# Graph mixing layer, then shared expert and top-two routed experts

A Trainium2 kernel in raw Bass, and a series of changes to it. Each change is traced through the code, then its result is given.

The kernel runs 16 batches through a software pipeline of steps, in which up to five batches stand at different stages: normalisation and adjacency transposes, projection and gating, residual add, router logits, and placement of rows for the experts. Rows are scattered into per-expert regions of a DRAM buffer; afterwards 80 blocks of 256 rows are read back, passed through the expert matrices as high and low float16 halves, and stored to `ys` for gathering. A shared expert covers every batch, and its first six batches are started around the end of the steps. PE computes into eight PSUM banks, ACT and DVE evacuate them, the sync queue moves most data, and Pool scatters and gathers. Ordering between engines comes from explicit semaphores, most of which count stages per batch or block, with `_even` and `_odd` pairs for double-buffered DMA transfers.

## The inputs

The reference program's inputs, by name, type and shape:

~~~text
x: float32 [16, 512, 128]
adj: float32 [16, 512, 512]
L0_gnn_W_t: float32 [128, 128]
L0_gnn_b_t: float32 [128]
L0_gnn_W_h: float32 [128, 128]
L0_gnn_theta: float32 [128, 128]
L0_ffn_Wr: float32 [128, 8]
L0_ffn_W1s: float32 [128, 512]
L0_ffn_b1s: float32 [512]
L0_ffn_W2s: float32 [512, 128]
L0_ffn_b2s: float32 [128]
L0_ffn_W1p: float32 [8, 128, 512]
L0_ffn_b1p: float32 [8, 512]
L0_ffn_W2p: float32 [8, 512, 128]
L0_ffn_b2p: float32 [8, 128]
~~~

## The kernel

This version passes the check below. Parts that the changes do not touch are left out, as marked.

~~~python
from contextlib import ExitStack
import concourse.bass as bass
from concourse import mybir
ALU = mybir.AluOpType
ACT = mybir.ActivationFunctionType
AX = mybir.AxisListType
F32 = mybir.dt.float32
F16 = mybir.dt.float16
I32 = mybir.dt.int32
P = 128
WS = 64.0
BLK = 256
GROUP_BATCHES = (10, 6)
GROUPS = len(GROUP_BATCHES)
RING = 11
AHEAD = 6
EARLY = 6
ACC = 4
BIG = 1.0e30
LN_EPS, DEG_EPS = 1e-5, 1e-6
HET = 5
MIX_HOM, MIX_OUT, MIX_ELU, MIX_X2, MIX_STATS, MIX = 4, 5, 6, 7, 8, 9
R_MASK, R_GAP, R_RANK_READ, R_IDX, ROUTE = 12, 13, 16, 19, 22
def build(nc, x, adj, W_t, b_t, W_h, theta, Wr, W1s, b1s, W2s, b2s, W1p, b1p, W2p, b2p, out):
    NB, S, D = x.shape
    T = S // P
    F = W1s.shape[1]
    FC = F // P
    E = Wr.shape[1]
    assert D == P and S == 512 and F == 512 and E == 8 and NB == sum(GROUP_BATCHES) and NB % 2 == EARLY % 2 == 0
    FIRST = [sum(GROUP_BATCHES[:g]) for g in range(GROUPS + 1)]
    REG = NB * S + BLK
    NBLKS = [(2 * n * S - E) // BLK + E for n in GROUP_BATCHES]
    NBLKS = [n + n % 2 for n in NBLKS]
    BLK0 = [sum(NBLKS[:g]) for g in range(GROUPS + 1)]
    NK, MOST = sum(NBLKS), max(NBLKS)
    BG = max(GROUP_BATCHES)
    PADROW = E * REG
    MAXB = BG * S // BLK
    rows = nc.dram_tensor("expert_rows", (PADROW + BLK, 2 * D), F16, kind="Internal").ap()
    ys = [nc.dram_tensor(f"expert_out{g}", (NBLKS[g] * BLK, D), F32, kind="Internal").ap() for g in range(GROUPS)]
    xc_dram = nc.dram_tensor("xn2_t", (NB * P, 2 * S), F16, kind="Internal").ap()
    with ExitStack() as ctx:
        def sb(name, shape, dt=F32):
            return ctx.enter_context(nc.sbuf_tensor(name, shape, dt))
        def sem(name):
            return ctx.enter_context(nc.semaphore(name))
        def sem2(name):
            return [sem(name + "_even"), sem(name + "_odd")]
        ps = ctx.enter_context(nc.psum_tensor("ps", [P, 8, 512], F32))
# ... lines 51 to 165 left out
        TABLES = 11
        def back(half, par, n):
            q = (par - n) % 2
            h = half + (par - n - q) // 2
            return 2 * h + q, h, q
        def known(b):
            return isinstance(b, int)
        def parts(b):
            return [not (known(b) and not 0 <= b - n < NB) for n in range(5)]
        def steps(eng, body):
            for half in (0, 1):
                body(half)
            with eng.Fori(2, NB // 2 - 1) as half:
                body(half)
            for half in range(NB // 2 - 1, NB // 2 + 2):
                body(half)
        def adds(i):
            half = GROUP_BATCHES[0] // 2
            if i < half:
                return range(2 * i, 2 * i + 2)
            return range(i + half, i + half + 1 if i < NB - EARLY - 1 else NB)
        CUTS = {0: (0, 1), 1: (2, 3), 2: (4,), NB - 1: (5,), NB: (6,), NB + 1: (7, 8)}
        def cut_in(step):
            return CUTS.get(step, ()) if known(step) else ()
        def cut_order(n):
            return (n - 1) % (E + 1)
        block = ctx.enter_context(nc.Block())
        @block.sync
        def _(sp):
            def x_load(b, turn, p):
                if not (known(b) and b < 2):
                    sp.wait_ge(xn_done, b - 1)
                sp.dma_start(xin[:, p], x[bass.ds(b, 1)].rearrange("a (t p) d -> p (a t) d", p=P)).then_inc(x_in[p], 16)
            def adj_load(b, turn, p):
                if not (known(b) and b < 2):
                    sp.wait_ge(adj_turned, T * (b - 1))
                    sp.wait_ge(deg_done, b - 1)
                sp.dma_start(adj_sb[:, p], adj[bass.ds(b, 1)].rearrange("a (t p) m -> p (a t) m", p=P)).then_inc(adj_in[p], 16)
            def residual_load(b, turn, p):
                if not (known(b) and b < 2):
                    sp.wait_ge(xn2_done, b - 1)
                    sp.sem_inc(x2_read, 1)
                    sp.wait_ge(x2_saved[p], 16 * turn)
                sp.dma_start(x2[:, p], x[bass.ds(b, 1)].rearrange("a (t p) d -> p (a t) d", p=P)).then_inc(res_in[p], 16)
            def x2_save(b, turn, p):
                sp.wait_ge(mix, MIX * b + MIX_X2)
                sp.dma_start(x2_all[:, bass.ds(b, 1), :], x2[:, p].rearrange("p t d -> p (t d)")).then_inc(x2_saved[p], 16)
            def xc_save(b, turn, p):
                sp.wait_ge(xc_out, b + 1)
                sp.dma_start(xc_dram[bass.ds(b * P, P), :], xc[:, p].rearrange("p h s -> p (h s)")).then_inc(xc_saved[p], 16)
            def keep_save(b, turn, p):
                sp.wait_ge(route, ROUTE * (b + 1))
                sp.dma_start(keep[:, bass.ds(b, 1), :], kp[:, p]).then_inc(keep_saved[p], 16)
            def body(half):
# ... lines 220 to 240 left out
            def xc_in(b):
                sp.wait_ge(xc_saved[b % 2], 16 * (b // 2 + 1))
                if b >= 2:
                    sp.wait_ge(sh_up, FC * (b - 1))
                sp.dma_start(xcb[:, b % 2].rearrange("p h s -> p (h s)"), xc_dram[b * P:(b + 1) * P, :]).then_inc(xcb_in[b % 2], 16)
            def weights_load(n):
                e, q = cut_order(n), n % 2
                if n >= 2:
                    sp.wait_ge(w_low, n - 1)
                u, d = (W1p[e], W2p[e]) if e < E else (W1s, W2s)
                sp.dma_start(w_stage[:, q, 0, :], u).then_inc(w_in[q], 16)
                sp.dma_start(w_stage[:, q, 1, :].rearrange("p (c d) -> p c d", c=FC), d.rearrange("(c p) d -> p c d", p=P)).then_inc(w_in[q], 16)
            x_load(0, 0, 0)
            adj_load(0, 0, 0)
            for src, dst in ((W_t, w_gnn[:, 0:D]), (W_h, w_gnn[:, D:2 * D]), (theta, w_gnn[:, 2 * D:3 * D]), (Wr, wr_f[:])):
                sp.dma_start(dst, src).then_inc(const_in, 16)
            sp.dma_start(bt_row[:], b_t.rearrange("(a d) -> a d", a=1)).then_inc(const_in, 16)
            for n in cut_in(0):
                weights_load(n)
            steps(sp, body)
            sp.wait_ge(pad_rows, 1)
            for e in range(E):
                row = sp.value_load(tab_pad[0:1, e:e + 1], min_val=0, max_val=PADROW - BLK)
                sp.dma_start(rows[bass.ds(row, BLK), :].rearrange("(s p) c -> p s c", p=P), zeros16[:]).then_inc(pad_zeroed, 16)
            sp.wait_ge(tables, TABLES * GROUPS + 2)
            sp.wait_ge(pad_zeroed, 16 * E)
            sp.wait_ge(empty_zeroed, 16)
            for q in range(2):
                sp.wait_ge(scattered[q], 16 * 2 * T * NB // 2)
            def block_in(k, q, first):
                row = sp.value_load(tab_row[0:1, bass.ds(k, 1)], min_val=0, max_val=PADROW)
                if not first:
                    sp.wait_ge(rows_turned, k - 1)
                sp.dma_start(rows_sb[:, q], rows[bass.ds(row, BLK), :].rearrange("(s p) c -> p s c", p=P)).then_inc(rows_in[q], 16)
            def block_out(g, n, q):
                sp.wait_ge(y_done, BLK0[g] + n + 1)
                sp.dma_start(ys[g][bass.ds(n * BLK, BLK), :].rearrange("(s p) d -> p s d", p=P), y_sb[:, q]).then_inc(y_saved[q], 16)
            for k in range(AHEAD):
                block_in(k, k % 2, k < 2)
# ... lines 280 to 290 left out
            def out_to(b):
                sp.wait_ge(sh_add, 2 * T * (b + 1))
                sp.dma_start(out[b].rearrange("(t p) d -> p t d", p=P), acc[:, b % ACC].rearrange("p (t d) -> p t d", d=D)
                             ).then_inc(out_saved[b % ACC], 16)
# ... lines 295 to 305 left out
        def _(pool):
            pool.memset(zeros16[:], 0.0).then_inc(const_made, 1)
            pool.memset(b1_rows[:], 0.0).then_inc(const_made, 1)
            pool.wait_ge(const_made, 2)
            pool.dma_start(b1_rows[0:E * FC, :], b1p.rearrange("e (c p) -> (e c) p", p=P)).then_inc(bias_in, 16)
            pool.dma_start(b1_rows[E * FC:(E + 1) * FC, :], b1s.rearrange("(c p) -> c p", p=P)).then_inc(bias_in, 16)
            pool.dma_start(b2[:], b2p.rearrange("(a e) d -> a e d", a=1).to_broadcast([P, E, D])).then_inc(bias_in, 16)
            pool.dma_start(b2s_bc[:], b2s.rearrange("(a d) -> a d", a=1).to_broadcast([P, D])).then_inc(bias_in, 16)
            pool.dma_start(rows[PADROW:PADROW + BLK, :].rearrange("(s p) c -> p s c", p=P), zeros16[:]).then_inc(empty_zeroed, 16)
            pool.memset(ident[:], 0.0).then_inc(const_made, 1)
            pool.memset(before[:], 1.0).then_inc(const_made, 1)
            pool.memset(ones16[:], 1.0).then_inc(const_made, 1)
            pool.memset(mhalf[:], -0.5).then_inc(const_made, 1)
            pool.memset(eps[:, :, 0:1], LN_EPS).then_inc(const_made, 1)
            pool.memset(eps[:, :, 1:2], DEG_EPS).then_inc(const_made, 1)
            pool.iota(iota_e[:], [[0, T], [1, E]], base=0, channel_multiplier=0, allow_small_or_imprecise_dtypes=True).then_inc(const_made, 1)
            pool.wait_ge(const_made, 9)
            pool.affine_select(out=ident[:], in_=ident[:], compare_op=ALU.not_equal, fill=1.0, base=0,
# ... lines 324 to 326 left out
            pool.wait_ge(const_made, 11)
            pool.tensor_copy(ident16[:], ident[:]).then_inc(const_made, 1)
            pool.iota(blk_iota[:], [[1, MOST]], base=0, channel_multiplier=0, allow_small_or_imprecise_dtypes=True).then_inc(const_made, 1)
            pool.iota(cap_iota[:], [[BLK, MAXB]], base=0, channel_multiplier=0, allow_small_or_imprecise_dtypes=True).then_inc(const_made, 1)
            pool.iota(reg_base[:], [[REG, E]], base=0, channel_multiplier=0, allow_small_or_imprecise_dtypes=True).then_inc(const_made, 1)
            pool.memset(prefix[:], 0.0).then_inc(const_made, 1)
            pool.memset(lower[:], 0.0).then_inc(const_made, 1)
# ... lines 334 to 345 left out
            def rsqrt2(half, par):
                b, turn, p = back(half, par, 2)
                pool.wait_ge(mix, MIX * (b + 1))
                pool.tensor_tensor(pw2[:], mv2[:, p, :, 1], eps[:, :, 0], ALU.add).then_inc(eps2, 1)
                pool.wait_ge(eps2, b + 1)
                pool.tensor_tensor(rs2[:, p], pw2[:], mhalf[:, :, 0], ALU.pow).then_inc(rsq2, 1)
            def scatter(half, par):
                b, turn, p = back(half, par, 4)
                pool.wait_ge(low_done, b + 1)
                pool.wait_ge(high_done, b + 1)
                pool.wait_ge(route, ROUTE * b + R_IDX)
                pool.sem_inc(rows_go, 1)
                for j in range(2 * T):
# ... lines 359 to 364 left out
                        scatter(half, par)
                    if s0:
                        rsqrt1(half, par)
                    if s2:
                        rsqrt2(half, par)
            steps(pool, body)
            for g in range(GROUPS):
                pool.wait_ge(indices, 3 * (g + 1))
                for q in range(2):
                    pool.wait_ge(y_saved[q], 16 * BLK0[g + 1] // 2)
                for b in range(FIRST[g], FIRST[g + 1]):
                    r = b % RING
                    if b >= RING:
                        pool.wait_ge(sh_add, 2 * T * (b - RING + 1))
                    for j in range(2 * T):
                        n = (b - FIRST[g]) * 2 * T + j
                        pool.indirect_dma_start(yg[:, r, j], None, ys[g],
                                                bass.IndirectOffsetOnAxis(ap=y_idx[:, g, n:n + 1], axis=0)).then_inc(gathered[r], 16)
        @block.scalar
        def _(act):
            def adj_to_sbuf(half, par, j):
                b, turn, p = back(half, par, 1)
                act.wait_ge(adj_turned, T * b + j + 1)
                if j == 0 and not (known(b) and b < 1):
                    act.wait_ge(hom_done, b)
                act.activation(adj_t[:, j], ps[:, j % 2], ACT.Copy).then_inc(adj_out, 1)
# ... lines 391 to 397 left out
            def xn_to_sbuf(half, par):
                b, turn, p = back(half, par, 1)
                act.wait_ge(xn_turned, b + 1)
                if not (known(b) and b < 1):
                    act.wait_ge(proj_done, T * b)
                act.activation(xn_t[:], ps[:, 2], ACT.Copy).then_inc(xn_out, 1)
# ... lines 404 to 424 left out
            def gap(half, par):
                b, turn, p = back(half, par, 4)
                act.wait_ge(route, ROUTE * b + R_GAP)
                act.activation(r_exp[:], r_gap[:], ACT.Exp, scale=1.0 / WS).then_inc(gap_exp, 1)
            def elu_floor(half, par):
                b, turn, p = back(half, par, 2)
                act.wait_ge(mix, MIX * b + MIX_OUT)
                act.activation(mix_m[:], mix_o[:], ACT.Relu, scale=-1.0).then_inc(elu_min, 1)
            def elu(half, par):
                b, turn, p = back(half, par, 2)
                act.wait_ge(elu_min, b + 1)
                act.activation(mix_e[:], mix_m[:], ACT.Exp, scale=-1.0).then_inc(elu_exp, 1)
            def xc_to_sbuf(half, par):
                b, turn, p = back(half, par, 3)
                act.wait_ge(xc_turned, b + 1)
                if not (known(b) and b < 2):
                    act.wait_ge(xc_saved[p], 16 * turn)
                act.activation(xc[:, p].rearrange("p h s -> p (h s)"), ps[:, 6].bitcast(F16), ACT.Copy).then_inc(xc_out, 1)
            def shared_gelu(b, q, first):
                for c in range(FC):
                    act.wait_ge(sh_up, FC * b + c + 1)
                    if c == 0 and not first:
                        act.wait_ge(sh_split, b - 1)
                        act.wait_ge(sh_down, b - 1)
                    act.activation(h_sb[:, q, c], ps[:, c], ACT.Gelu, bias=b1[:, E * FC + c:E * FC + c + 1], scale=1.0 / WS)
                    act.activation(h_hi[:, q, c], ps[:, c], ACT.Gelu, bias=b1[:, E * FC + c:E * FC + c + 1],
                                   scale=1.0 / WS).then_inc(sh_h, 1)
            def cut_high(n):
                e, q = cut_order(n), n % 2
                act.wait_ge(w_in[q], 32 * (n // 2 + 1))
                act.activation(w1[:, e, 0, :], w_stage[:, q, 0, :], ACT.Copy, scale=WS)
                act.activation(w2[:, e, :, 0], w_stage[:, q, 1, :].rearrange("p (c d) -> p c d", c=FC), ACT.Copy, scale=WS).then_inc(w_high, 1)
            def body(half):
                for par in range(2):
# ... lines 459 to 463 left out
                        degrees(half, par)
                    if s3:
                        high(half, par)
                    if s1:
                        adj_to_sbuf(half, par, 0)
                        adj_to_sbuf(half, par, 1)
                        xn_to_sbuf(half, par)
                    if s3:
                        xc_to_sbuf(half, par)
                    if known(b) and b == NB + 2:
                        act.wait_ge(b1_out, 1)
                        act.wait_ge(adj_turned, T * NB)
                        shared_gelu(0, 0, True)
                    if s1:
                        adj_to_sbuf(half, par, 2)
                    if s2:
                        elu_floor(half, par)
                    if s1:
                        adj_to_sbuf(half, par, 3)
                    if s2:
                        elu(half, par)
                    if s1:
                        messages(half, par, (0, 1, 2, 3))
                    for n in cut_in(b):
                        cut_high(n)
                    if known(b) and b == 0:
                        act.wait_ge(b1_turned, 1)
                        act.activation(b1[:], ps[:, 6, 0:(E + 1) * FC], ACT.Copy).then_inc(b1_out, 1)
                    if known(b) and b == NB + 3:
                        shared_gelu(1, 1, True)
            steps(act, body)
            for b in range(2, EARLY):
                shared_gelu(b, b % 2, b < 2)
            act.wait_ge(tables, TABLES * GROUPS + 2)
            act.wait_ge(sh_split, EARLY)
            def gelu(k, q, first):
                e = act.value_load(tab_e[0:1, bass.ds(k, 1)], min_val=0, max_val=E - 1)
                if not first:
                    act.wait_ge(split_done, k - 1)
                for c in range(FC):
# ... lines 504 to 507 left out
                    if c % 2:
                        last.then_inc(h_done, 1)
            def xb_to_sbuf(k, q, first):
                act.wait_ge(rows_turned, k + 1)
                if not first:
                    act.wait_ge(up_done, 2 * (k - 1))
                act.activation(xb[:, q].rearrange("p h s -> p (h s)"), ps[:, 6 + q].bitcast(F16)[:, 0:2 * BLK], ACT.Copy).then_inc(xb_out, 1)
# ... lines 515 to 530 left out
        def _(dve):
# ... lines 532 to 540 left out
            def normalise2_tile(half, par, t):
                b, turn, p = back(half, par, 3)
                if t == 0:
                    dve.wait_ge(rsq2, b + 1)
                    if not (known(b) and b < 1):
                        dve.wait_ge(high_done, b)
                last = dve.tensor_scalar(xn2[:, t], x2[:, p, t], mv2[:, p, t, 0:1], rs2[:, p, t:t + 1], ALU.subtract, ALU.mult)
                if t == T - 1:
                    last.then_inc(xn2_done, 1)
            def low(half, par):
                b, turn, p = back(half, par, 3)
                dve.wait_ge(high_done, b + 1)
                dve.tensor_tensor(xr[:, p, :, 1, :], xn2[:], xr[:, p, :, 0, :], ALU.subtract).then_inc(low_done, 1)
# ... lines 554 to 559 left out
            def first_stats_ready(half, par):
                b = back(half, par, 0)[0]
                dve.wait_ge(stats1, 2 * b + 1)
                if not (known(b) and b < 2):
                    dve.wait_ge(eps1, b - 1)
            def first_variances(half, par):
                b, turn, p = back(half, par, 0)
                for t in range(T):
                    last = dve.bn_aggr(mvd[:, p, t, 0:2], stats[:, t])
                last.then_inc(stats1, 1)
            def het_tile(half, par, t):
                b, turn, p = back(half, par, 1)
                dve.wait_ge(th_done, T * b + t + 1)
                dve.scalar_tensor_tensor(out=het[:, t], in0=th[:, t], scalar=1.0, in1=ps[:, 3 + t % 2, D:2 * D],
                                         op0=ALU.subtract, op1=ALU.mult).then_inc(het_done, 1)
            def gate_of(half, par):
                dve.tensor_scalar(gate[:], th[:], 0.5, 0.5, ALU.mult, ALU.add).then_inc(het_done, 1)
# ... lines 577 to 586 left out
            def elu_max(half, par):
                b = back(half, par, 2)[0]
                dve.wait_ge(elu_exp, b + 1)
                dve.scalar_tensor_tensor(out=mix_o[:], in0=mix_e[:], scalar=-1.0, in1=mix_o[:], op0=ALU.add, op1=ALU.max).then_inc(mix, 1)
            def residual(half, par):
                b, turn, p = back(half, par, 2)
                dve.wait_ge(res_in[p], 16 * (turn + 1))
                dve.wait_ge(mix, MIX * b + MIX_ELU)
                dve.tensor_tensor(x2[:, p], x2[:, p], mix_o[:], ALU.add).then_inc(mix, 1)
# ... lines 596 to 603 left out
            def second_stats_ready(half, par):
                b = back(half, par, 2)[0]
                dve.wait_ge(mix, MIX * b + MIX_STATS)
                if not (known(b) and b < 2):
                    dve.wait_ge(eps2, b - 1)
            def second_variances(half, par):
                b, turn, p = back(half, par, 2)
                for t in range(T):
                    last = dve.bn_aggr(mv2[:, p, t], stats2[:, t])
                last.then_inc(mix, 1)
            def choose(half, par, s1, s2, s3):
# ... lines 615 to 618 left out
                def less(logit, top, n):
                    dve.wait_ge(route, r + n)
                    dve.tensor_tensor(r_ne[:], logit, r_top[:, top].unsqueeze(2).to_broadcast([P, T, E]), ALU.is_lt).then_inc(route, 1)
                def candidates(n):
                    dve.wait_ge(route, r + n)
                    dve.scalar_tensor_tensor(out=r_cand[:], in0=r_ne[:], scalar=64.0, in1=iota_e[:], op0=ALU.mult, op1=ALU.add).then_inc(route, 1)
                def least(n):
                    dve.wait_ge(route, r + n)
                    dve.tensor_reduce(r_idx[:], r_cand[:], AX.X, ALU.min).then_inc(route, 1)
                def one_hot(k, n):
                    dve.wait_ge(route, r + n)
                    dve.tensor_tensor(hot[k], iota_e[:], r_idx[:].unsqueeze(2).to_broadcast([P, T, E]), ALU.is_equal).then_inc(route, 1)
# ... lines 631 to 643 left out
                if s3:
                    dve.wait_ge(route, r + 5)
                    dve.scalar_tensor_tensor(out=r_l2[:], in0=hot[0], scalar=-BIG, in1=lg, op0=ALU.mult, op1=ALU.add).then_inc(route, 1)
                if s2:
                    residual(half, par)
# ... lines 649 to 684 left out
            def place(half, par, s1, s3, s4):
# ... lines 686 to 698 left out
                if s4:
                    dve.wait_ge(route, r + 16)
                    dve.tensor_tensor(r_prod[:].rearrange("p (k t) e -> p k (t e)", k=2), hot2,
                                      r_pos[:].rearrange("p t e -> p (t e)").unsqueeze(1).to_broadcast([P, 2, T * E]), ALU.mult).then_inc(route, 1)
                if s1:
                    normalise_tile(half, par, 3)
                if s4:
                    dve.wait_ge(route, r + 17)
                    dve.tensor_reduce(pos, r_prod[:], AX.X, ALU.add).then_inc(route, 1)
                    if not (known(b) and b < 2):
                        dve.wait_ge(scattered[p], 16 * 2 * T * turn)
                    dve.wait_ge(route, r + R_IDX - 1)
                    dve.tensor_copy(idx[:, p], pos).then_inc(route, 1)
                    dve.wait_ge(gap_exp, b + 1)
                    dve.tensor_scalar(r_sum[:], r_exp[:], 1.0, WS, ALU.add, ALU.mult).then_inc(route, 1)
                    dve.wait_ge(route, r + 20)
                    dve.reciprocal(w[:, 0:T], r_sum[:]).then_inc(route, 1)
                if s3:
                    normalise2_tile(half, par, 0)
                    normalise2_tile(half, par, 1)
                if s4:
                    dve.wait_ge(route, r + 21)
                    dve.tensor_tensor(w[:, T:2 * T], w[:, 0:T], r_exp[:], ALU.mult).then_inc(route, 1)
                if s3:
                    normalise2_tile(half, par, 2)
                    normalise2_tile(half, par, 3)
            def shared_split(b):
                q = b % 2
                dve.wait_ge(sh_h, FC * (b + 1))
                if b >= 2:
                    dve.wait_ge(sh_down, b - 1)
                dve.tensor_tensor(h_lo[:, q], h_sb[:, q], h_hi[:, q], ALU.subtract).then_inc(sh_split, 1)
            def shared_out(b):
                dve.wait_ge(sh_down, b + 1)
                if b < EARLY:
                    dve.wait_ge(x2_saved[b % 2], 16 * (b // 2 + 1))
                dve.scalar_tensor_tensor(out=x2_all[:, b], in0=ps[:, 4 + b % 2], scalar=1.0 / WS, in1=x2_all[:, b],
                                         op0=ALU.mult, op1=ALU.add).then_inc(sh_comb, 1)
            def cut_low(n):
                e, q = cut_order(n), n % 2
                dve.wait_ge(w_high, n + 1)
                dve.scalar_tensor_tensor(out=w1[:, e, 1, :], in0=w_stage[:, q, 0, :], scalar=WS, in1=w1[:, e, 0, :],
                                         op0=ALU.mult, op1=ALU.subtract)
                dve.scalar_tensor_tensor(out=w2[:, e, :, 1], in0=w_stage[:, q, 1, :].rearrange("p (c d) -> p c d", c=FC), scalar=WS,
                                         in1=w2[:, e, :, 0], op0=ALU.mult, op1=ALU.subtract).then_inc(w_low, 1)
            def body(half):
                for par in range(2):
# ... lines 746 to 751 left out
                    if s3:
                        low(half, par)
                    if s0:
                        first_variances(half, par)
                    if s2:
                        combine(half, par)
                    choose(half, par, s1, s2, s3)
                    for n in cut_in(b):
                        cut_low(n)
                    if known(b) and b == NB + 3:
                        shared_split(0)
                    if known(b) and b == 0:
                        cut_router_weights()
            def cut_router_weights():
                dve.wait_ge(const_in, 16 * 5)
                dve.wait_ge(bias_in, 16 * 4)
                dve.tensor_scalar(wr16[:, 0], wr_f[:], WS, None, ALU.mult).then_inc(setup_v, 1)
                dve.tensor_tensor(b2[:], b2[:], b2s_bc[:].unsqueeze(1).to_broadcast([P, E, D]), ALU.add).then_inc(setup_v, 1)
                dve.wait_ge(setup_v, 1)
                dve.scalar_tensor_tensor(out=wr16[:, 1], in0=wr_f[:], scalar=WS, in1=wr16[:, 0], op0=ALU.mult, op1=ALU.subtract).then_inc(setup_v, 1)
                dve.wait_ge(setup_v, 3)
                dve.tensor_scalar(b2[:], b2[:], WS, None, ALU.mult).then_inc(setup_v, 1)
            dve.wait_ge(const_in, 16 * 5)
            dve.tensor_copy(bt16[:, 0], bt_row[:]).then_inc(bt_cut, 1)
# ... lines 776 to 778 left out
            def make_tables(g):
                m = TABLES * g
                own, n = [BLK0[g], BLK0[g + 1]], NBLKS[g]
                t_past, t_eraw, t_used, t_off, t_row, numbers = (t[:, 0:n] for t in (t_past_all, t_eraw_all, t_used_all, t_off_all, t_row_all, blk_iota))
                dve.tensor_tensor(t_cmp[:], cap_iota[:].unsqueeze(1).to_broadcast([P, E, MAXB]),
                                  t_cnt[:, g].unsqueeze(2).to_broadcast([P, E, MAXB]), ALU.is_lt).then_inc(tables, 1)
                dve.wait_ge(tables, m + 1)
                dve.tensor_reduce(t_nblk[:], t_cmp[:], AX.X, ALU.add).then_inc(tables, 1)
                dve.wait_ge(tables, m + 2)
                dve.tensor_tensor(t_low[:], lower[:], t_nblk[:].unsqueeze(1).to_broadcast([P, E, E]), ALU.mult).then_inc(tables, 1)
                dve.wait_ge(tables, m + 3)
                dve.tensor_reduce(t_start[:], t_low[:], AX.X, ALU.add).then_inc(tables, 1)
                dve.wait_ge(tables, m + 4)
                dve.tensor_tensor(t_end[:], t_start[:], t_nblk[:], ALU.add)
                dve.scalar_tensor_tensor(out=t_delta[:, g], in0=t_start[:], scalar=float(BLK), in1=t_first[:, g], op0=ALU.mult, op1=ALU.subtract).then_inc(tables, 1)
                dve.wait_ge(tables, m + 5)
                dve.tensor_tensor(t_past, t_end[:].unsqueeze(1).to_broadcast([P, n, E]),
                                  numbers.unsqueeze(2).to_broadcast([P, n, E]), ALU.is_le).then_inc(tables, 1)
                dve.wait_ge(tables, m + 6)
                dve.tensor_reduce(t_eraw, t_past, AX.X, ALU.add).then_inc(tables, 1)
                dve.wait_ge(tables, m + 7)
                dve.tensor_scalar(t_used, t_eraw, float(E), None, ALU.is_lt)
                dve.tensor_scalar(t_ef[:, own[0]:own[1]], t_eraw, float(E - 1), None, ALU.min)
                dve.tensor_tensor(t_past, t_eraw.unsqueeze(2).to_broadcast([P, n, E]),
                                  iota_e[:, 0, :].unsqueeze(1).to_broadcast([P, n, E]), ALU.is_equal)
                dve.tensor_scalar(t_row, numbers, float(BLK), float(-PADROW), ALU.mult, ALU.add).then_inc(tables, 1)
                dve.wait_ge(tables, m + 8)
                dve.tensor_tensor(t_past, t_past, t_delta[:, g].unsqueeze(1).to_broadcast([P, n, E]), ALU.mult)
                dve.tensor_tensor(t_row, t_row, t_used, ALU.mult).then_inc(tables, 1)
                dve.wait_ge(tables, m + 9)
                dve.tensor_reduce(t_off, t_past, AX.X, ALU.add).then_inc(tables, 1)
                dve.wait_ge(tables, m + 10)
                dve.scalar_tensor_tensor(out=tab_row[:, own[0]:own[1]], in0=t_row, scalar=float(PADROW), in1=t_off,
                                         op0=ALU.add, op1=ALU.subtract).then_inc(tables, 1)
            def make_indices(g):
                n = GROUP_BATCHES[g]
                y_prod, y_off = y_prod_all[:, 0:n * 2 * T], y_off_all[:, 0:n * 2 * T]
                dve.tensor_tensor(y_prod.rearrange("p (b k) e -> p b k e", b=n),
                                  keep[:, FIRST[g]:FIRST[g + 1], 0:2 * T * E].rearrange("p b (k e) -> p b k e", e=E),
                                  t_delta[:, g].unsqueeze(1).unsqueeze(1).to_broadcast([P, n, 2 * T, E]), ALU.mult).then_inc(indices, 1)
                dve.wait_ge(indices, 3 * g + 1)
                dve.tensor_reduce(y_off, y_prod, AX.X, ALU.add).then_inc(indices, 1)
# ... lines 821 to 823 left out
            def add_up(b):
# ... lines 825 to 832 left out
                for k in range(2):
                    if k == 1:
                        dve.wait_ge(sh_add, 2 * T * b + T)
                    for t in range(T):
                        a = total[:, t * D:(t + 1) * D]
                        dve.scalar_tensor_tensor(out=a, in0=yg[:, r, k * T + t], scalar=wb[:, q, k * T + t:k * T + t + 1],
                                                 in1=a if k else x2_all[:, b, t * D:(t + 1) * D],
                                                 op0=ALU.mult, op1=ALU.add).then_inc(sh_add, 1)
            for q in range(2):
                dve.wait_ge(keep_saved[q], 16 * NB // 2)
# ... lines 843 to 849 left out
            dve.wait_ge(count_done, 1)
            dve.tensor_copy(t_cnt[:].rearrange("p g e -> p (g e)"), ps[:, 7, 128:128 + GROUPS * E]).then_inc(counted, 1)
            for g in range(GROUPS):
                dve.wait_ge(counted, 4 + g)
                dve.tensor_tensor(t_first[:, g + 1], t_first[:, g], t_cnt[:, g], ALU.add).then_inc(counted, 1)
            dve.wait_ge(counted, 4 + GROUPS)
            dve.tensor_copy(tab_pad[:], t_first[:, GROUPS]).then_inc(pad_rows, 1)
            for g in range(GROUPS):
                make_tables(g)
                shared_split(1 + g)
                shared_out(g)
            dve.tensor_copy(tab_e[:], t_ef[:, 0:NK])
            dve.scalar_tensor_tensor(out=t_pair[:], in0=t_ef[:, 1:NK + 3], scalar=float(E), in1=t_ef[:, 0:NK + 2], op0=ALU.mult, op1=ALU.add).then_inc(tables, 1)
            dve.wait_ge(tables, TABLES * GROUPS + 1)
            dve.scalar_tensor_tensor(out=tab_four[:], in0=t_pair[:, 2:NK + 2], scalar=float(E * E), in1=t_pair[:, 0:NK],
                                     op0=ALU.mult, op1=ALU.add).then_inc(tables, 1)
            for q in range(2):
                dve.wait_ge(x2_saved[q], 16 * NB // 2)
            for b in range(1 + GROUPS, EARLY):
                shared_split(b)
                shared_out(b - 1)
            shared_out(EARLY - 1)
            for g in range(GROUPS):
                make_indices(g)
            dve.wait_ge(sh_down, EARLY)
            def split(k, q, first):
                dve.wait_ge(h_done, 2 * (k + 1))
                if not first:
                    dve.wait_ge(down_done, k - 1)
                dve.tensor_copy(h_hi[:, q, :, 0:BLK], h_sb[:, q, :, 0:BLK]).then_inc(split_hi, 1)
                dve.wait_ge(split_hi, k + 1)
                dve.tensor_tensor(h_lo[:, q, :, 0:BLK], h_sb[:, q, :, 0:BLK], h_hi[:, q, :, 0:BLK], ALU.subtract).then_inc(split_done, 1)
            def y_to_sbuf(k, turn, q, first):
                e = dve.value_load(tab_e[0:1, bass.ds(k, 1)], min_val=0, max_val=E - 1)
                dve.wait_ge(down_done, k + 1)
                if not first:
                    dve.wait_ge(y_saved[q], 16 * turn)
                o = ps[:, 4 + q].rearrange("p (s h d) -> p s h d", s=2, h=2)
                dve.tensor_tensor(y_half[:, q], o[:, :, 1], b2[:, bass.ds(e, 1), :].to_broadcast([P, 2, D]), ALU.add).then_inc(y_part, 1)
# ... lines 889 to 913 left out
        def _(pe):
            def turn_adj(half, par, n, j):
                b, turn, p = back(half, par, n)
                if j == 0:
                    pe.wait_ge(adj_in[p], 16 * (turn + 1))
                if not (known(b) and b == 0 and j < 2):
                    pe.wait_ge(adj_out, T * b + j - 1)
                for t in range(T):
                    last = pe.transpose(ps[:, j % 2, t * P:(t + 1) * P], adj_sb[:, p, t, j * P:(j + 1) * P], ident[:])
                last.then_inc(adj_turned, 1)
            def turn_xn(half, par):
                b, turn, p = back(half, par, 1)
# ... lines 926 to 931 left out
            def turn_xc(half, par):
                b, turn, p = back(half, par, 3)
                pe.wait_ge(low_done, b + 1)
                if known(b) and b == 0:
                    pe.wait_ge(b1_out, 1)
                else:
                    pe.wait_ge(xc_out, b)
# ... lines 939 to 942 left out
            def project(half, par, tiles):
                b, turn, p = back(half, par, 1)
                pe.wait_ge(xn_out, b + 1)
                for t in tiles:
# ... lines 947 to 951 left out
                    pe.matmul(ps[:, 3 + t % 2, 0:D], ones16[0:1, :], bt16[:, 0], start=False, stop=False)
                    pe.matmul(ps[:, 3 + t % 2, 0:D], ones16[0:1, :], bt16[:, 1], start=False, stop=True).then_inc(proj_done, 1)
            def logits(half, par):
                b, turn, p = back(half, par, 3)
# ... lines 956 to 958 left out
                else:
                    pe.wait_ge(route, ROUTE * (b - 1) + R_RANK_READ)
                for t in range(T):
                    o = ps[:, 7, t * E:(t + 1) * E]
# ... lines 963 to 978 left out
            def rank(half, par):
                b, turn, p = back(half, par, 3)
                pe.wait_ge(route, ROUTE * b + R_MASK)
                def o(t):
                    return ps[:, 7, 64 + t * E:64 + T * E]
                pe.matmul(o(0), before[:], r_mask[:, p].rearrange("p t e -> p (t e)"), start=True, stop=False)
                for t in range(T - 1):
                    for u in range(t + 1, T):
                        pe.matmul(ps[:, 7, 64 + u * E:64 + (u + 1) * E], ones16[:], r_mask[:, p, t], start=False, stop=False)
                for u in range(T):
                    last = pe.matmul(ps[:, 7, 64 + u * E:64 + (u + 1) * E], ones16[:], prefix[:, p], start=False, stop=(u == T - 1))
                last.then_inc(rank_done, 1)
            def body(half):
                for par in range(2):
# ... lines 993 to 1006 left out
                        project(half, par, (0, 1))
                    if s0:
                        turn_adj(half, par, 0, 0)
                    if s1:
                        project(half, par, (2, 3))
                    if s0:
                        turn_adj(half, par, 0, 1)
                    if s3:
                        rank(half, par)
                    if known(b) and b == 0:
                        pe.wait_ge(bias_in, 16 * 4)
                        pe.transpose(ps[:, 6, 0:P], b1_rows[:], ident[:]).then_inc(b1_turned, 1)
                    if known(b) and b == NB + 1:
                        pe.wait_ge(w_low, 1)
                        shared_up(0, 0, 0, True)
                    if known(b) and b == NB + 2:
                        shared_up(1, 1, 0, False)
            def shared_up(b, q, turn, first):
                pe.wait_ge(xcb_in[q], 16 * (turn + 1))
                for c in range(FC):
                    if not first:
                        pe.wait_ge(sh_h, FC * (b - 1) + c + 1)
                    hi, lo = (w1[:, E, h, c * P:(c + 1) * P] for h in range(2))
                    pe.matmul(ps[:, c], hi, xcb[:, q, 0], start=True, stop=False)
                    pe.matmul(ps[:, c], hi, xcb[:, q, 1], start=False, stop=False)
                    pe.matmul(ps[:, c], lo, xcb[:, q, 0], start=False, stop=True).then_inc(sh_up, 1)
            def shared_down(b, q, first):
                pe.wait_ge(sh_split, b + 1)
                if not first:
                    pe.wait_ge(sh_comb, b - 1)
                for t in range(T):
                    o = ps[:, 4 + q, t * D:(t + 1) * D]
                    for c in range(FC):
                        hh, hl = h_hi[:, q, c, t * P:(t + 1) * P], h_lo[:, q, c, t * P:(t + 1) * P]
                        pe.matmul(o, hh, w2[:, E, c, 0], start=(c == 0), stop=False)
                        pe.matmul(o, hh, w2[:, E, c, 1], start=False, stop=False)
                        last = pe.matmul(o, hl, w2[:, E, c, 0], start=False, stop=(c == FC - 1))
                last.then_inc(sh_down, 1)
            pe.wait_ge(const_made, 12)
            pe.wait_ge(const_in, 16 * 5)
            pe.wait_ge(bt_cut, 2)
            steps(pe, body)
            pe.wait_ge(counted, 3)
            last = pe.matmul(ps[:, 7, 128:128 + GROUPS * E], ones16[:], t_own[:].rearrange("p g e -> p (g e)"), start=True, stop=True)
            last.then_inc(count_done, 1)
            for b in range(EARLY):
                shared_down(b, b % 2, b < 2)
                if b + 2 < EARLY:
                    shared_up(b + 2, b % 2, b // 2 + 1, False)
            pe.wait_ge(tables, TABLES * GROUPS + 2)
            pe.wait_ge(w_low, E + 1)
            pe.wait_ge(sh_h, FC * EARLY)
            pe.wait_ge(sh_comb, EARLY)
            def expert(k):
                return pe.value_load(tab_e[0:1, bass.ds(k, 1)], min_val=0, max_val=E - 1)
            def turn_rows(k, turn, q, first):
                pe.wait_ge(rows_in[q], 16 * (turn + 1))
                if not first:
# ... lines 1065 to 1069 left out
                last.then_inc(rows_turned, 1)
            def up(e, k, q, first):
                pe.wait_ge(xb_out, k + 1)
                if not first:
                    pe.wait_ge(h_done, 2 * (k - 1))
                for c in range(FC):
# ... lines 1076 to 1080 left out
                    if c % 2:
                        last.then_inc(up_done, 1)
            def down(e, k, q, first):
                pe.wait_ge(split_done, k + 1)
                if not first:
# ... lines 1086 to 1127 left out
_INS = ['x', 'adj', 'L0_gnn_W_t', 'L0_gnn_b_t', 'L0_gnn_W_h', 'L0_gnn_theta', 'L0_ffn_Wr', 'L0_ffn_W1s', 'L0_ffn_b1s',
        'L0_ffn_W2s', 'L0_ffn_b2s', 'L0_ffn_W1p', 'L0_ffn_b1p', 'L0_ffn_W2p', 'L0_ffn_b2p']
_OUTS = [((16, 512, 128), 'float32')]
def kernel(**inputs):
# ... lines 1132 to 1137 left out
    for name in _INS:
        a = _np.ascontiguousarray(inputs[name])
        arrays[f"in_{name}_dram"] = a
        args.append(nc.dram_tensor(f"in_{name}_dram", a.shape, _mybir.dt.from_np(a.dtype), kind="ExternalInput").ap())
    for i, (shape, dtype) in enumerate(_OUTS):
        dt = _mybir.dt.from_np(_np.dtype(dtype))
        args.append(nc.dram_tensor(f"out_{i}_dram", shape, dt, kind="ExternalOutput").ap())
# ... lines 1145 to 1149 left out
~~~

## The check

Each version is built for the chip and then run in the instruction-level simulator with its race detector on. The run must end, and the outputs must be finite and agree with the reference within bounds. A version can fail by a data race (a PSUM bank conflict among them), a semaphore race, a deadlock, NaN or inf, wrong values, a read of memory that it has not written, or a refusal by the build. The simulator fills memory that was never written with NaN and refuses most reads of bytes that still belong to an earlier tile.

## Change 1, to the kernel above

This one passes the check and is taken as given; some later changes start from it.

~~~diff
--- before.py
+++ after.py
@@ -184,9 +184,9 @@
             if i < half:
                 return range(2 * i, 2 * i + 2)
             return range(i + half, i + half + 1 if i < NB - EARLY - 1 else NB)
-        CUTS = {0: (0, 1), 1: (2, 3), 2: (4,), NB - 1: (5,), NB: (6,), NB + 1: (7, 8)}
         def cut_in(step):
-            return CUTS.get(step, ()) if known(step) else ()
+            first = 2 * (step - (NB - 1))
+            return [n for n in (first, first + 1) if 0 <= n <= E and known(step)]
         def cut_order(n):
             return (n - 1) % (E + 1)
         block = ctx.enter_context(nc.Block())
~~~

## Change 2, on top of change 1

~~~diff
--- before.py
+++ after.py
@@ -20,7 +20,7 @@
 LN_EPS, DEG_EPS = 1e-5, 1e-6
 HET = 5
 MIX_HOM, MIX_OUT, MIX_ELU, MIX_X2, MIX_STATS, MIX = 4, 5, 6, 7, 8, 9
-R_MASK, R_GAP, R_RANK_READ, R_IDX, ROUTE = 12, 13, 16, 19, 22
+R_MASK, R_GAP, R_RANK_READ, R_IDX, ROUTE = 12, 13, 16, 20, 22
 def build(nc, x, adj, W_t, b_t, W_h, theta, Wr, W1s, b1s, W2s, b2s, W1p, b1p, W2p, b2p, out):
     NB, S, D = x.shape
     T = S // P
@@ -255,8 +255,6 @@
             for src, dst in ((W_t, w_gnn[:, 0:D]), (W_h, w_gnn[:, D:2 * D]), (theta, w_gnn[:, 2 * D:3 * D]), (Wr, wr_f[:])):
                 sp.dma_start(dst, src).then_inc(const_in, 16)
             sp.dma_start(bt_row[:], b_t.rearrange("(a d) -> a d", a=1)).then_inc(const_in, 16)
-            for n in cut_in(0):
-                weights_load(n)
             steps(sp, body)
             sp.wait_ge(pad_rows, 1)
             for e in range(E):
@@ -470,10 +468,6 @@
                         xn_to_sbuf(half, par)
                     if s3:
                         xc_to_sbuf(half, par)
-                    if known(b) and b == NB + 2:
-                        act.wait_ge(b1_out, 1)
-                        act.wait_ge(adj_turned, T * NB)
-                        shared_gelu(0, 0, True)
                     if s1:
                         adj_to_sbuf(half, par, 2)
                     if s2:
@@ -489,7 +483,11 @@
                     if known(b) and b == 0:
                         act.wait_ge(b1_turned, 1)
                         act.activation(b1[:], ps[:, 6, 0:(E + 1) * FC], ACT.Copy).then_inc(b1_out, 1)
-                    if known(b) and b == NB + 3:
+                    if known(b) and b == NB + 1:
+                        act.wait_ge(b1_out, 1)
+                        act.wait_ge(adj_turned, T * NB)
+                        shared_gelu(0, 0, True)
+                    if known(b) and b == NB + 2:
                         shared_gelu(1, 1, True)
             steps(act, body)
             for b in range(2, EARLY):
@@ -730,8 +728,7 @@
                 dve.tensor_tensor(h_lo[:, q], h_sb[:, q], h_hi[:, q], ALU.subtract).then_inc(sh_split, 1)
             def shared_out(b):
                 dve.wait_ge(sh_down, b + 1)
-                if b < EARLY:
-                    dve.wait_ge(x2_saved[b % 2], 16 * (b // 2 + 1))
+                dve.wait_ge(x2_saved[b % 2], 16 * (b // 2 + 1))
                 dve.scalar_tensor_tensor(out=x2_all[:, b], in0=ps[:, 4 + b % 2], scalar=1.0 / WS, in1=x2_all[:, b],
                                          op0=ALU.mult, op1=ALU.add).then_inc(sh_comb, 1)
             def cut_low(n):
@@ -758,8 +755,11 @@
                     choose(half, par, s1, s2, s3)
                     for n in cut_in(b):
                         cut_low(n)
+                    if known(b) and b == NB + 2:
+                        shared_split(0)
                     if known(b) and b == NB + 3:
-                        shared_split(0)
+                        shared_split(1)
+                        shared_out(0)
                     if known(b) and b == 0:
                         cut_router_weights()
             def cut_router_weights():
@@ -856,8 +856,8 @@
             dve.tensor_copy(tab_pad[:], t_first[:, GROUPS]).then_inc(pad_rows, 1)
             for g in range(GROUPS):
                 make_tables(g)
-                shared_split(1 + g)
-                shared_out(g)
+                shared_split(2 + g)
+                shared_out(1 + g)
             dve.tensor_copy(tab_e[:], t_ef[:, 0:NK])
             dve.scalar_tensor_tensor(out=t_pair[:], in0=t_ef[:, 1:NK + 3], scalar=float(E), in1=t_ef[:, 0:NK + 2], op0=ALU.mult, op1=ALU.add).then_inc(tables, 1)
             dve.wait_ge(tables, TABLES * GROUPS + 1)
@@ -865,7 +865,7 @@
                                      op0=ALU.mult, op1=ALU.add).then_inc(tables, 1)
             for q in range(2):
                 dve.wait_ge(x2_saved[q], 16 * NB // 2)
-            for b in range(1 + GROUPS, EARLY):
+            for b in range(2 + GROUPS, EARLY):
                 shared_split(b)
                 shared_out(b - 1)
             shared_out(EARLY - 1)
@@ -1013,14 +1013,12 @@
                         turn_adj(half, par, 0, 1)
                     if s3:
                         rank(half, par)
-                    if known(b) and b == 0:
-                        pe.wait_ge(bias_in, 16 * 4)
-                        pe.transpose(ps[:, 6, 0:P], b1_rows[:], ident[:]).then_inc(b1_turned, 1)
                     if known(b) and b == NB + 1:
                         pe.wait_ge(w_low, 1)
                         shared_up(0, 0, 0, True)
                     if known(b) and b == NB + 2:
                         shared_up(1, 1, 0, False)
+                        shared_down(0, 0, True)
             def shared_up(b, q, turn, first):
                 pe.wait_ge(xcb_in[q], 16 * (turn + 1))
                 for c in range(FC):
@@ -1045,14 +1043,18 @@
             pe.wait_ge(const_made, 12)
             pe.wait_ge(const_in, 16 * 5)
             pe.wait_ge(bt_cut, 2)
+            pe.wait_ge(bias_in, 16 * 4)
+            pe.transpose(ps[:, 6, 0:P], b1_rows[:], ident[:]).then_inc(b1_turned, 1)
             steps(pe, body)
+            shared_up(2, 0, 1, False)
             pe.wait_ge(counted, 3)
             last = pe.matmul(ps[:, 7, 128:128 + GROUPS * E], ones16[:], t_own[:].rearrange("p g e -> p (g e)"), start=True, stop=True)
             last.then_inc(count_done, 1)
-            for b in range(EARLY):
-                shared_down(b, b % 2, b < 2)
-                if b + 2 < EARLY:
-                    shared_up(b + 2, b % 2, b // 2 + 1, False)
+            shared_down(1, 1, True)
+            for b in range(2, EARLY):
+                if b + 1 < EARLY:
+                    shared_up(b + 1, (b + 1) % 2, (b + 1) // 2, False)
+                shared_down(b, b % 2, False)
             pe.wait_ge(tables, TABLES * GROUPS + 2)
             pe.wait_ge(w_low, E + 1)
             pe.wait_ge(sh_h, FC * EARLY)
~~~

The change sets `R_IDX` to 20, moves the bias transpose before the steps, drops a `weights_load` loop and starts the shared expert's stages earlier. Two things are to be checked: whether `route` can reach `r + R_IDX - 1` before the copy into `idx` in `place`, and whether the reordered `shared_up`, `shared_down`, `shared_split` and `shared_out` waits form no cycle across engines.

In `place`, DVE itself raises `route`, and a batch totals `ROUTE` = 22. Counting back from the last product into `w`, which is number 22, `reciprocal` is 21, `r_sum` is 20, the copy into `idx` is 19 and the `tensor_reduce` into `pos` is 18. With `R_IDX` at 20, `dve.wait_ge(route, r + R_IDX - 1)` demands the 19th increment in front of the copy. Batch 0 is placed at step 4, the first pass of the `Fori`. There the count is 18, and the 19th belongs to the copy behind the wait. The Trainium skill's page "PSUM — Partial Sum Buffer" calls the VectorE queue strict FIFO, so DVE waits for itself.

Behind the copy stands `normalise2_tile` for batch 1, hence the second `xn2_done` and `low_done`. `residual_load` of batch 3 and `turn_xc` of batch 1 need those, and Pool's `scatter` needs `ROUTE * b + R_IDX`, so the other queues stop too.

The moved shared stages stand at steps 17 to 19 or after `steps`. No engine reaches them, so their waits do not come into play.

Verdict: it deadlocks.

Result: the version deadlocked.

~~~text
DeadlockException: Deadlock detected!
simulate(): machine quiescent with 7 timeline(s) still parked — deadlock:
  Core 0: DVE waits for an instruction of its own.
  The program has branches, so an instruction said to be still to come may never run.
  Core 0: DVE is stuck at I-2688 (TensorCopy, kernel.py:709): route (Sem154) is 18 and must be >= 19. DVE I-2669 (TensorTensor, kernel.py:693) adds 1 on each pass of its loop, and DVE is stuck in that loop at I-2688; 160 more instructions would add to it.
  Core 0: SP is stuck at I-108 (EventSemaphore, just before kernel.py:209): xn2_done (Sem146) is 1 and must be >= 2. DVE I-2706 (TensorScalarPtr, kernel.py:545) would add 1, but comes 11 instructions after I-2688, where DVE is stuck; 6 more instructions would add to it.
[cut]
~~~

## Change 3, on top of change 1

~~~diff
--- before.py
+++ after.py
@@ -255,8 +255,6 @@
             for src, dst in ((W_t, w_gnn[:, 0:D]), (W_h, w_gnn[:, D:2 * D]), (theta, w_gnn[:, 2 * D:3 * D]), (Wr, wr_f[:])):
                 sp.dma_start(dst, src).then_inc(const_in, 16)
             sp.dma_start(bt_row[:], b_t.rearrange("(a d) -> a d", a=1)).then_inc(const_in, 16)
-            for n in cut_in(0):
-                weights_load(n)
             steps(sp, body)
             sp.wait_ge(pad_rows, 1)
             for e in range(E):
@@ -1013,9 +1011,6 @@
                         turn_adj(half, par, 0, 1)
                     if s3:
                         rank(half, par)
-                    if known(b) and b == 0:
-                        pe.wait_ge(bias_in, 16 * 4)
-                        pe.transpose(ps[:, 6, 0:P], b1_rows[:], ident[:]).then_inc(b1_turned, 1)
                     if known(b) and b == NB + 1:
                         pe.wait_ge(w_low, 1)
                         shared_up(0, 0, 0, True)
@@ -1045,6 +1040,8 @@
             pe.wait_ge(const_made, 12)
             pe.wait_ge(const_in, 16 * 5)
             pe.wait_ge(bt_cut, 2)
+            pe.wait_ge(bias_in, 16 * 4)
+            pe.transpose(ps[:, 6, 0:P], b1_rows[:], ident[:]).then_inc(b1_turned, 1)
             steps(pe, body)
             pe.wait_ge(counted, 3)
             last = pe.matmul(ps[:, 7, 128:128 + GROUPS * E], ones16[:], t_own[:].rearrange("p g e -> p (g e)"), start=True, stop=True)
~~~

The change removes the `weights_load` loop before the steps and moves the transpose of `b1_rows` from step 0 to before `steps(pe, body)`. Two things are to be checked: whether `cut_in(0)` is empty, so that every `weights_load` is still issued, and whether `bias_in` and `const_made` cover `b1_rows` and `ident`, with `ps` bank 6 left alone until `b1_out` is raised.

`NB` is 16, so for step 0 `first` is `2 * (0 - 15)` = -30, and neither -30 nor -29 meets `0 <= n <= E`. The removed loop ran over an empty list and issued no DMA, so no `w_in` count and no `w_low` wait changes.

Pool clears `b1_rows`, waits for `const_made` 2 and issues four DMAs that each add 16 to `bias_in`, two of them into `b1_rows`; none waits for PE. The Trainium skill's page "DMA: Bandwidth & Descriptors" says that the full increment means the data has landed, so 64 covers all four. PE has already waited for `const_made` 12, the same wait on which the `turn_adj` transposes of step 0 rely for `ident`.

The transpose fills columns 0 to 127 of bank 6. `parts(0)` holds only for n = 0, and `turn_adj` with j 0 and 1 writes banks 0 and 1. At step 0 ACT waits for `b1_turned`, copies 36 columns and raises `b1_out`. `turn_xc`, whose result `xc_to_sbuf` reads from bank 6, waits for `b1_out` at batch 0.

Verdict: it passes the check.

Result: the version passed the check.

## Change 4, to the kernel above

~~~diff
--- before.py
+++ after.py
@@ -255,8 +255,6 @@
             for src, dst in ((W_t, w_gnn[:, 0:D]), (W_h, w_gnn[:, D:2 * D]), (theta, w_gnn[:, 2 * D:3 * D]), (Wr, wr_f[:])):
                 sp.dma_start(dst, src).then_inc(const_in, 16)
             sp.dma_start(bt_row[:], b_t.rearrange("(a d) -> a d", a=1)).then_inc(const_in, 16)
-            for n in cut_in(0):
-                weights_load(n)
             steps(sp, body)
             sp.wait_ge(pad_rows, 1)
             for e in range(E):
~~~

The change removes the loop before the steps in which the sync queue issues `weights_load` for the cuts of step 0. Two things are to be checked: whether every `n` that `CUTS` lists for step 0 still has a `weights_load` raising `w_in` for `cut_high(n)`, and whether the `w_low` waits of the remaining `weights_load` calls can all be met.

`CUTS[0]` is `(0, 1)`. `weights_load(n)` issues two DMAs of 16 each on `w_in[n % 2]`, and `cut_high(n)` waits for `32 * (n // 2 + 1)`, a threshold that counts exactly one load per `n`. The loop taken out issued loads 0 and 1. At step 0 ACT still runs `for n in cut_in(b):`, and `cut_high(0)` waits for `w_in[0]` at 32 while it stands at 0.

The table lists 2 to 8 for the other steps. Each of those loads takes the branch `if n >= 2:` and waits for `w_low` at `n - 1`, which is 1 or more. The first `w_low` increment comes from `cut_low(0)` on DVE, which waits for `w_high` at 1, and the first `w_high` increment comes from `cut_high(0)`.

The circle is closed: `w_in[0]` at 32 needs an even load from 2 to 8, that load needs `w_low` at 1 or more, that needs `w_high` at 1, and that needs `w_in[0]` at 32. All three counters stay at 0, with ACT and DVE held inside step 0.

Verdict: it deadlocks.

Result: the version deadlocked.

~~~text
DeadlockException: Deadlock detected!
simulate(): machine quiescent with 49 timeline(s) still parked — deadlock:
  core 0 I-1546: parked on SemWait { wait: SyncWait { sync_type: semaphore, id: 102, ant_name: Some("w_in_even"), wait_mode: sem_ge_imm, wait_value: Some(32), wait_reg: None }, receive_overhead_ns: 8 }
  core 0 I-1547: parked on DeviceAcquire { device: Engine { engine: Activation, component: WAIT_STAGE }, role: OTHER, parts: DeviceParts { mask: 65535, mode: 0 } }
  core 0 I-1549: parked on DeviceAcquire { device: Engine { engine: Activation, component: WAIT_STAGE }, role: OTHER, parts: DeviceParts { mask: 65535, mode: 0 } }
  core 0 I-1550: parked on DeviceAcquire { device: Engine { engine: Activation, component: WAIT_STAGE }, role: OTHER, parts: DeviceParts { mask: 65535, mode: 0 } }
[cut]
~~~
